# A change to a kernel

A Trainium2 kernel in raw Bass. Each change is traced through the code before it is run; then its result is given, and at the end why.

## The inputs

From the reference program:

~~~python
kernel_name = 'mk_perceiver_d2_seqx_r8_4ee57b'
~~~

The reference program's inputs, by name, type and shape:

~~~text
x: float32 [16, 64, 256]
ctx_512: float32 [16, 128, 64]
L0_xattn_Wq: float32 [2048, 256]
L0_xattn_w_kc_q: float32 [16, 128, 192]
L0_xattn_w_kc_kv: float32 [16, 128, 64]
L0_xattn_W_qr: float32 [16, 192, 64]
L0_xattn_W_kr: float32 [16, 64, 64]
L0_xattn_Wo: float32 [256, 2048]
L0_attn_c_attn_w: float32 [256, 768]
L0_attn_c_attn_b: float32 [768]
L0_attn_c_proj_w: float32 [256, 256]
L0_attn_c_proj_b: float32 [256]
L0_attn_cam_gate: float32 [128]
L0_attn_cam_w0: float32 [1]
L0_attn_cam_w1: float32 [1]
L0_ffn_w_gate: float32 [1024, 256]
L0_ffn_w_up: float32 [1024, 256]
L0_ffn_w_down: float32 [256, 1024]
L0_ffn_ln_weight: float32 [1024]
L1_xattn_Wq: float32 [2048, 256]
L1_xattn_w_kc_q: float32 [16, 128, 192]
L1_xattn_w_kc_kv: float32 [16, 128, 64]
L1_xattn_W_qr: float32 [16, 192, 64]
L1_xattn_W_kr: float32 [16, 64, 64]
L1_xattn_Wo: float32 [256, 2048]
L1_attn_W_Q: float32 [16, 256, 128]
L1_attn_b_Q: float32 [16, 128]
L1_attn_W_K: float32 [16, 256, 128]
L1_attn_b_K: float32 [16, 128]
L1_attn_W_V: float32 [16, 256, 128]
L1_attn_b_V: float32 [16, 128]
L1_attn_W_O: float32 [16, 128, 256]
L1_attn_b_O: float32 [256]
L1_ffn_w_gating: float32 [2, 256, 1024]
L1_ffn_w_linear: float32 [1024, 256]
~~~

## The kernel

This version passes the check below. Parts that the changes do not touch are left out, as marked.

~~~python
from contextlib import ExitStack
import numpy as np
import concourse.bass as bass
from concourse import mybir
ALU = mybir.AluOpType
ACT = mybir.ActivationFunctionType
AX = mybir.AxisListType
F32 = mybir.dt.float32
F16 = mybir.dt.float16
BF16 = mybir.dt.bfloat16
F8 = mybir.dt.float8e4
P = 128
B, S, D = 16, 64, 256
L, DC, DCQ, R, K = 128, 64, 192, 64, 128
H = 16
PAIRS = H // 2
TILES = B * S // P
CC = D // P
TH = TILES // 2
# ... lines 20 to 38 left out
        mm = nc.tensor.matmul(out, lhs, rhs, start=(n == 0), stop=(n == last))
# ... lines 40 to 42 left out
def normalise_steps(nc, g, tag, banks=None, store=None, groups=((0, TH), (TH, TILES)), sem=None):
    m = g.m
    sem = sem or g.sem
# ... lines 46 to 61 left out
        rows = slice(*groups[q])
# ... lines 63 to 71 left out
        rows = slice(*groups[q])
# ... lines 73 to 76 left out
        rows = slice(*groups[q])
# ... lines 78 to 80 left out
    def scale(dve, q):
        dve.wait_ge(rstd_done, q + 1)
        for t in range(*groups[q]):
            nc.vector.tensor_scalar(m.all_xn[:, t, :], m.x[:, t, :], m.all_moments[:, t, 0:1],
                                    m.all_rstd[:, t:t + 1], ALU.subtract, ALU.mult).then_inc(normed, 1)
# ... lines 86 to 93 left out
    def high(act, k):
# ... lines 95 to 97 left out
        else:
            nc.scalar.activation(m.xt_hi[:, :, 2 * k:2 * k + 2, :], turn[k], ACT.Copy).then_inc(hi_done, 1)
    def low(dve, k):
        dve.wait_ge(hi_done, k + 1)
        nc.vector.tensor_tensor(m.xt_lo[:, :, 2 * k:2 * k + 2, :], turn[k],
                                m.xt_hi[:, :, 2 * k:2 * k + 2, :], ALU.subtract).then_inc(lo_done, 1)
# ... lines 104 to 119 left out
    def scalar(act):
        for k in range(TWOS):
            high(act, k)
# ... lines 123 to 125 left out
    ln.rstd, ln.transpose, ln.high, ln.low = rstd, transpose, high, low
# ... lines 127 to 129 left out
def rotate_keys_steps(nc, g, own):
    m, a = g.m, g.a
    kv = own.enter_context(nc.sbuf_tensor("kv", [P, B, DC], F32))
    crossed = own.enter_context(nc.sbuf_tensor("kv_crossed", [P, B, DC], F32))
# ... lines 134 to 139 left out
    def gpsimd(pool):
        hd = DC // 2
        cos = m.kcos[:].unsqueeze(1).broadcast_to([P, B, DC])
        sin = m.ksin[:].unsqueeze(1).broadcast_to([P, B, DC])
        pool.wait_ge(kv_loaded, 48)
        for out, first, table in ((m.kv2[:, :, 0, :], kv[:], cos),
                                  (crossed[:, :, 0:hd], kv[:, :, hd:DC], sin[:, :, 0:hd]),
                                  (crossed[:, :, hd:DC], kv[:, :, 0:hd], sin[:, :, hd:DC])):
# ... lines 148 to 153 left out
    bank = [g.bank[k][:] for k in (6, 7)]
# ... lines 155 to 162 left out
    def scalar(act, groups):
        for q in groups:
            act.wait_ge(kv_turned, q + 1)
            nc.scalar.activation(m.kvt_hi[:, 4 * q:4 * q + 4, :],
                                 bank[q % 2].rearrange("p (b l) -> p b l", b=4), ACT.Copy).then_inc(kv_hi, 1)
    def vector(dve, groups):
        for q in groups:
            dve.wait_ge(kv_hi, q + 1)
            nc.vector.tensor_tensor(m.kvt_lo[:, 4 * q:4 * q + 4, :],
                                    bank[q % 2].rearrange("p (b l) -> p b l", b=4),
                                    m.kvt_hi[:, 4 * q:4 * q + 4, :], ALU.subtract).then_inc(kv_lo, 1)
# ... lines 174 to 179 left out
def latent_query_steps(nc, g, tag, done, first_bank, products=1):
# ... lines 181 to 183 left out
    def high(act, n, u, half):
        act.wait_ge(done, products * (2 * n + half + 1))
        src = g.bank[first_bank + half][:].rearrange("p (b s) -> p b s", b=BH)
        for e in range(2):
            nc.scalar.activation(m.q_stack[0:HD, half * BH:(half + 1) * BH, 2 * n + e, :],
                                 src[e * HD:(e + 1) * HD], ACT.Copy).then_inc(hi_done, 1)
    def low(dve, n, u, half):
        dve.wait_ge(hi_done, 2 * (2 * n + half) + 2)
        src = g.bank[first_bank + half][:].rearrange("p (b s) -> p b s", b=BH)
        for e in range(2):
            at = (slice(half * BH, (half + 1) * BH), 2 * n + e)
            nc.vector.tensor_tensor(m.q_stack[HD:P, at[0], at[1], :], src[e * HD:(e + 1) * HD],
                                    m.q_stack[0:HD, at[0], at[1], :], ALU.subtract).then_inc(lo_done, 1)
    lat = Fields()
    lat.high, lat.low, lat.hi_done, lat.lo_done = high, low, hi_done, lo_done
    return lat
def prepare_attention_weights(nc, g, own):
# ... lines 201 to 214 left out
    def split(pool):
# ... lines 216 to 218 left out
        nc.gpsimd.tensor_tensor(out=m.attn_w_lo[:], in0=raw[:], in1=m.attn_w_hi[:],
                                op=ALU.subtract).then_inc(stepped, 1)
# ... lines 221 to 226 left out
def ternary_weight_steps(nc, g, own):
# ... lines 228 to 233 left out
    bank = g.bank[5][:, 0:3]
# ... lines 235 to 249 left out
    def round_weights(pool):
        count = [0]
        def after(ins):
            count[0] += 1
            ins.then_inc(stepped, 1)
# ... lines 255 to 266 left out
def cross_project_plain(nc, g):
    m, a = g.m, g.a
    Q2 = DCQ // 2
    with ExitStack() as own:
        def sb(name, shape, dt):
            return own.enter_context(nc.sbuf_tensor(name, shape, dt))
        wq, wkr, wkv, wo = m.wq, m.wkr, m.wkv, m.wo
        wkcq = [sb(f"wkcq{u}", [Q2, 2, 2, K], F32) for u in range(2)]
        wqr = [sb(f"wqr{u}", [R, 2, DCQ], F32) for u in range(2)]
        fold_a = sb("fold_a", [Q2, 2, 2, DC], F32)
        fold_b = sb("fold_b", [P, 2, DC], F32)
# ... lines 278 to 280 left out
        a_done, a_kept = g.sem("p0_a_done"), g.sem("p0_a_kept")
# ... lines 282 to 285 left out
        lat = latent_query_steps(nc, g, "p0", q_done, 4)
        bank_a = g.bank[0][0:Q2, 0:4 * DC].rearrange("p (h c d) -> p h c d", h=2, c=2)
        bank_b = g.bank[1][:, 0:2 * DC].rearrange("p (h d) -> p h d", h=2)
        bank_m = g.bank[2][:, 0:CC * P].rearrange("p (c n) -> p c n", c=CC)
        bank_o = g.bank[3][:, 0:D]
        LOADS = 6
# ... lines 292 to 307 left out
        def _(sp):
            x_in = a["x"].rearrange("(t p) d -> p t d", p=P)
            for n in range(PAIRS):
# ... lines 311 to 313 left out
                for dst, name in ((wqr, "l0_wqr"), (wkr, "l0_wkr"), (wkcq, "l0_wkcq"), (wq, "l0_wq"),
# ... lines 315 to 327 left out
        def _(pe):
            def multiply_a(n, u, trips):
                pe.wait_ge(loaded[u], 16 * LOADS * trips)
                wait(pe, a_kept, n)
                for h in range(2):
                    for c in range(2):
                        mm = nc.tensor.matmul(bank_a[:, h, c, :], wqr[u][:, h, c * Q2:(c + 1) * Q2],
                                              wkr[u][:, h, :], start=True, stop=True)
                mm.then_inc(a_done, 1)
            def multiply_o(n, u):
                wait(pe, o_kept, n)
                for h in range(2):
                    mm = nc.tensor.matmul(bank_o[h * DC:(h + 1) * DC, :], wkv[u][:, h, :],
                                          wo[u][:, h, :], start=True, stop=True)
                mm.then_inc(o_done, 1)
            def multiply_b(n, u):
                pe.wait_ge(a_kept, n + 1)
# ... lines 345 to 349 left out
            def multiply_m(n, u):
                pe.wait_ge(b_kept, n + 1)
                wait(pe, m_lo, n)
                for c in range(CC):
                    for h in range(2):
                        mm = nc.tensor.matmul(bank_m[:, c, h * DC:(h + 1) * DC],
                                              wq[u][:, h, c * P:(c + 1) * P], fold_b[:, h, :],
# ... lines 357 to 368 left out
            def step(n, u, i, more):
# ... lines 370 to 379 left out
                if later(n):
                    multiply_a(n + 2, u, i + 2)
# ... lines 382 to 384 left out
            multiply_a(0, 0, 1)
# ... lines 386 to 391 left out
            multiply_a(1, 1, 1)
            pair_loop(step)
        @block.scalar
        def _(act):
            def keep_a(n):
                act.wait_ge(a_done, n + 1)
                wait(act, b_done, n)
                nc.scalar.activation(fold_a[:], bank_a, ACT.Copy).then_inc(a_kept, 1)
            def keep_o(n):
                act.wait_ge(o_done, n + 1)
                nc.scalar.activation(m.out_hi[:, n, :], bank_o, ACT.Copy).then_inc(o_high, 1)
            def keep_b(n):
                act.wait_ge(b_done, n + 1)
                wait(act, m_done, n)
                nc.scalar.activation(fold_b[:], bank_b, ACT.Copy).then_inc(b_kept, 1)
            def keep_m(n, u):
                act.wait_ge(m_done, n + 1)
                wait(act, q_done, 2 * (n - 1))
                nc.scalar.activation(fold_hi[u][:], bank_m, ACT.Copy).then_inc(m_hi, 1)
            def step(n, u, i, more):
# ... lines 412 to 414 left out
                lat.high(act, n, u, 0)
                if isinstance(n, int) and n == 0:
                    for k in (2, 3):
                        ln.high(act, k)
# ... lines 419 to 423 left out
                lat.high(act, n, u, 1)
# ... lines 425 to 430 left out
            for k in (0, 1):
                ln.high(act, k)
# ... lines 433 to 435 left out
        def _(dve):
            def keep_m(n, u):
                dve.wait_ge(m_hi, n + 1)
                nc.vector.tensor_tensor(fold_lo[u][:], bank_m, fold_hi[u][:],
                                        ALU.subtract).then_inc(m_lo, 1)
            def keep_o(n):
                dve.wait_ge(o_high, n + 1)
                nc.vector.tensor_tensor(m.out_lo[:, n, :], bank_o, m.out_hi[:, n, :],
                                        ALU.subtract).then_inc(o_kept, 1)
# ... lines 445 to 465 left out
def cross_attention(nc, g, tag, weights=None):
    m = g.m
    HP = PAIRS // 2
    with ExitStack() as own:
        def sb(name, shape, dt):
            return own.enter_context(nc.sbuf_tensor(f"{tag}_{name}", shape, dt))
        probs = [sb(f"probs{u}", [P, PAIRS, L], F32) for u in range(2)]
        probs_t = [sb(f"probs_t{u}", [P, PAIRS, P], F32) for u in range(2)]
        keys = [sb(f"keys{u}", [P, DC], F32) for u in range(2)]
# ... lines 475 to 498 left out
        def _(pe):
# ... lines 500 to 515 left out
            def mix(b, u):
# ... lines 517 to 519 left out
                for e in range(2):
                    mm = nc.tensor.matmul(mix_view[e * DC:(e + 1) * DC], keys[u][:],
# ... lines 522 to 569 left out
        def _(act):
# ... lines 571 to 578 left out
            def step(i, v, head, middle, tail):
                for u in range(2):
# ... lines 581 to 583 left out
                    if middle:
                        act.wait_ge(mixed, b + 1)
                        wait(act, out_done, i - 2)
                        nc.scalar.activation(ctx_hi[1 - v][:, :, u, :], mix_view, ACT.Copy).then_inc(mix_high, 1)
                    if head:
                        exponentials(j, u, 1)
                    if middle and not head:
                        ln.high(act, u)
# ... lines 592 to 618 left out
        def _(dve):
# ... lines 620 to 624 left out
            def keep_low(b, w, u):
                dve.wait_ge(mix_high, b + 1)
                nc.vector.tensor_tensor(ctx_lo[w][:, :, u, :], mix_view, ctx_hi[w][:, :, u, :],
                                        ALU.subtract).then_inc(mix_kept, 1)
# ... lines 629 to 676 left out
def self_attention_cam(nc, g, ln, inputs, prep):
# ... lines 678 to 680 left out
    with ExitStack() as own:
        def sb(name, shape, dt=F32):
            return own.enter_context(nc.sbuf_tensor(f"sa_{name}", shape, dt))
# ... lines 684 to 815 left out
        def _(act):
# ... lines 817 to 824 left out
            def softmax_norm(w, t):
                act.wait_ge(inverted[w], t + 1)
                nc.scalar.activation(probs[w][:], probs[w][:], ACT.Copy, scale=inverse[w][:]).then_inc(normed[w], 1)
            for i in range(STEPS):
                if i:
# ... lines 830 to 832 left out
                    nc.scalar.activation(probs_t[:, turns(i), :], turn_bank[:, turns(i), :],
                                         ACT.Copy).then_inc(turn_kept, 1)
# ... lines 835 to 848 left out
                if i == 2:
                    for k in (2, 3):
                        ln.high(act, k)
                if has(i - 3):
# ... lines 853 to 855 left out
                    nc.scalar.activation(ctx_t[:], mix_bank, ACT.Copy).then_inc(mix_kept, 1)
# ... lines 857 to 928 left out
def ternary_input_steps(nc, g, own):
    m = g.m
    def sb(name, shape, dt=F32):
        return own.enter_context(nc.sbuf_tensor(f"tx_{name}", shape, dt))
# ... lines 933 to 938 left out
        rows = slice(2 * p, 2 * p + 2)
# ... lines 940 to 942 left out
        dve.drain()
        for t in (2 * p, 2 * p + 1):
            nc.vector.bn_aggr(m.all_moments[:, t, :], m.all_stats[:, t, :])
        dve.drain()
        nc.vector.tensor_scalar(m.all_var[:, rows], m.all_moments[:, rows, 1], LN_EPS, None,
                                ALU.add).then_inc(moments_done, 1)
    def rstd(pool, p):
        rows = slice(2 * p, 2 * p + 2)
        pool.wait_ge(moments_done, p + 1)
        nc.gpsimd.tensor_tensor(out=m.all_rstd[:, rows], in0=m.all_var[:, rows],
                                in1=m.minus_half[:].broadcast_to([P, 2]), op=ALU.pow).then_inc(rstd_done, 1)
    def quantise(dve, p):
        rows = slice(2 * p, 2 * p + 2)
        dve.wait_ge(rstd_done, p + 1)
        for t in (2 * p, 2 * p + 1):
            nc.vector.tensor_scalar(m.all_xn[:, t, :], m.x[:, t, :], m.all_moments[:, t, 0:1],
                                    m.all_rstd[:, t:t + 1], ALU.subtract, ALU.mult)
        dve.drain()
        nc.vector.tensor_reduce(step_size[:, rows], m.all_xn[:, rows, :], AX.X, ALU.max, apply_absolute_value=True)
        dve.drain()
        nc.vector.tensor_scalar(step_size[:, rows], step_size[:, rows], QUANT_EPS, 1.0 / QUANT_MAX, ALU.max, ALU.mult)
        dve.drain()
        nc.vector.reciprocal(x_inv[:, rows], step_size[:, rows])
        nc.vector.tensor_scalar(gate_scale[:, rows], step_size[:, rows], m.ffn_mean[:, 0:1], None, ALU.mult)
        nc.vector.tensor_scalar(up_scale[:, rows], step_size[:, rows], m.ffn_mean[:, 1:2], None, ALU.mult)
        dve.drain()
        for e, t in enumerate((2 * p, 2 * p + 1)):
            nc.vector.tensor_scalar(rounded[:, e, :], m.all_xn[:, t, :], x_inv[:, t:t + 1], ROUND,
                                    ALU.mult, ALU.add)
        nc.vector.tensor_scalar(up_full[:, rows], up_scale[:, rows], QUANT_MAX, None, ALU.mult)
        nc.vector.scalar_tensor_tensor(square_scale[:, rows], up_scale[:, rows], 1.0 / FFN, up_scale[:, rows],
                                       ALU.mult, ALU.mult)
        dve.drain()
        nc.vector.tensor_scalar(x_int[:, rows, :], rounded[:], ROUND, QUANT_MAX,
                                ALU.subtract, ALU.min).then_inc(ready, 1)
    inputs = Fields()
    inputs.statistics, inputs.rstd, inputs.quantise, inputs.ready = statistics, rstd, quantise, ready
    inputs.x_int, inputs.gate_scale, inputs.up_scale = x_int, gate_scale, up_scale
    inputs.up_full, inputs.square_scale = up_full, square_scale
    return inputs
A_PARTS = ((0, 0, 96, 0, 0), (0, 96, 32, 1, 0), (1, 0, 64, 1, 32), (1, 64, 64, 2, 0),
# ... lines 984 to 1035 stand in the diff
def ternary_ffn(nc, g, inputs):
    m = g.m
    FT, FH, PAIRS_X = FFN // P, FFN // 2, TILES // 2
    with ExitStack() as own:
        def sb(name, shape, dt=F32):
            return own.enter_context(nc.sbuf_tensor(f"tf_{name}", shape, dt))
        x_t = sb("x_t", [P, CC, TILES, P], BF16)
        gate = [sb(f"gate{u}", [P, 2, FH]) for u in range(2)]
        h = [sb(f"h{u}", [P, FFN]) for u in range(2)]
        hw = [sb(f"hw{u}", [P, FFN]) for u in range(2)]
        square = sb("square", [P, FFN])
        h_int = [sb(f"h_int{u}", [P, FFN], BF16) for u in range(2)]
        h_t = [sb(f"h_t{u}", [P, FT, P], BF16) for u in range(2)]
        squares, mean_sq, rms = sb("squares", [P, TILES]), sb("mean_sq", [P, TILES]), sb("rms", [P, TILES])
        largest, h_max, h_inv = sb("largest", [P, TILES]), sb("h_max", [P, TILES]), sb("h_inv", [P, TILES])
        h_scale, down_scale = sb("h_scale", [P, TILES]), sb("down_scale", [P, TILES])
        magic = sb("magic", [P, 1])
        x_turned, x_kept = g.sem("tf_x_turned"), g.sem("tf_x_kept")
        gated, upped, silued = g.sem("tf_gated"), g.sem("tf_upped"), g.sem("tf_silued")
        multiplied, squared, mean_done = g.sem("tf_multiplied"), g.sem("tf_squared"), g.sem("tf_mean")
        rms_done, weighted, scaled = g.sem("tf_rms"), g.sem("tf_weighted"), g.sem("tf_scaled")
        rounded, filled = g.sem("tf_rounded"), g.sem("tf_filled")
        h_ready, h_turned, h_kept = g.sem("tf_h_ready"), g.sem("tf_h_turned"), g.sem("tf_h_kept")
        down_done, added = g.sem("tf_down"), g.sem("tf_added")
        gate_bank, up_bank = [g.bank[0][:], g.bank[1][:]], [g.bank[2][:], g.bank[3][:]]
        h_bank = g.bank[5][:].bitcast(BF16).rearrange("p (c n) -> p c n", c=FT)
        x_bank = [g.bank[k][:].bitcast(BF16)[:, 0:2 * CC * P].rearrange("p (c t n) -> p c t n", c=CC, t=2)
                  for k in (4, 5, 4, 4)]
        down_bank = [g.bank[6][:, 0:D], g.bank[7][:, 0:D]]
        first, ln = first_quad_steps(nc, g), g.ln1
# ... lines 1066 to 1072 stand in the diff
        def _(sp):
            for u in range(2):
                load_rotary_pair(nc, g, sp, u, u)
        @block.gpsimd
        def _(pool):
            nc.gpsimd.memset(magic[:], ROUND).then_inc(filled, 1)
            inputs.rstd(pool, PAIRS_X - 1)
            first.gpsimd(pool)
            for t in range(TILES):
                pool.wait_ge(multiplied, 2 * t + 2)
                wait(pool, h_ready, t - 1)
                nc.gpsimd.tensor_tensor(out=hw[t % 2][:], in0=h[t % 2][:], in1=m.ln_weight[:],
                                        op=ALU.mult).then_inc(weighted, 1)
                pool.wait_ge(mean_done, t + 1)
                nc.gpsimd.tensor_tensor(out=rms[:, t:t + 1], in0=mean_sq[:, t:t + 1], in1=m.minus_half[:],
                                        op=ALU.pow).then_inc(rms_done, 1)
            for q in range(2):
                ln.rstd(pool, q)
        @block.tensor
        def _(pe):
            def turn_x(p):
                pe.wait_ge(inputs.ready, p + 1)
                wait(pe, x_kept, 1 if p == 2 else p if p == 3 else 0)
                for t in range(2):
                    for c in range(CC):
                        mm = nc.tensor.transpose(x_bank[p][:, c, t, :],
                                                 inputs.x_int[:, 2 * p + t, c * P:(c + 1) * P], m.ident_h[:])
                mm.then_inc(x_turned, 1)
            def gate_up(t, q):
                pe.wait_ge(x_kept, t // 2 + 1)
                cols = slice(q * FH, (q + 1) * FH)
                wait(pe, silued, 2 * (t - 1) + q + 1)
                accumulate(nc, gate_bank[q], [(x_t[:, c, t, :], m.ffn_w[0][:, c, cols])
                                              for c in range(CC)]).then_inc(gated, 1)
                wait(pe, multiplied, 2 * (t - 1) + q + 1)
                accumulate(nc, up_bank[q], [(x_t[:, c, t, :], m.ffn_w[1][:, c, cols])
                                            for c in range(CC)]).then_inc(upped, 1)
            def down(t):
                pe.wait_ge(h_kept, t + 1)
                wait(pe, added, t - 1)
                accumulate(nc, down_bank[t % 2], [(h_t[t % 2][:, c, :], m.ffn_w[2][:, c, :])
                                                  for c in range(FT)]).then_inc(down_done, 1)
# ... lines 1115 to 1124 left out
            for i in range(STEPS):
# ... lines 1126 to 1135 left out
                if i in FOLDS:
                    pe.wait_ge(x_kept, PAIRS_X)
                    first.tensor(pe, FOLDS[i])
        @block.scalar
        def _(act):
            def keep_x(p):
                act.wait_ge(x_turned, p + 1)
                nc.scalar.activation(x_t[:, :, 2 * p:2 * p + 2, :], x_bank[p], ACT.Copy).then_inc(x_kept, 1)
# ... lines 1144 to 1158 left out
            def keep_h(t):
                act.wait_ge(h_turned, t + 1)
                wait(act, down_done, t - 1)
                nc.scalar.activation(h_t[t % 2][:], h_bank, ACT.Copy).then_inc(h_kept, 1)
# ... lines 1163 to 1165 left out
            for i in range(STEPS):
# ... lines 1167 to 1178 left out
                if i in FOLDS:
                    first.scalar(act, FOLDS[i])
        @block.vector
        def _(dve):
# ... lines 1183 to 1210 left out
            def integers(t):
                dve.wait_ge(rounded, t + 1)
                wait(dve, h_turned, t - 1)
                nc.vector.tensor_scalar(h_int[t % 2][:], hw[t % 2][:], ROUND, QUANT_MAX,
                                        ALU.subtract, ALU.min).then_inc(h_ready, 1)
# ... lines 1216 to 1220 left out
            for i in range(STEPS):
# ... lines 1222 to 1241 left out
                if i in FOLDS:
                    first.vector(dve, FOLDS[i])
                if i == TILES:
                    ln.count(dve, 0)
                if i == TILES + 1:
                    dve.wait_ge(added, TILES - 2)
                    for t in range(1, TH):
                        ln.count(dve, t)
                    for t in range(TH):
                        ln.aggregate(dve, t)
                    ln.variance(dve, 0)
                    for t in (TH, TH + 1):
                        ln.count(dve, t)
                        ln.aggregate(dve, t)
def load_rotary_pair(nc, g, eng, n, u):
    load_large_fold(nc, g, eng, n, u)
    load_small_fold(nc, g, eng, n, u)
    load_output_fold(nc, g, eng, n, u)
def load_large_fold(nc, g, eng, n, u):
    for dst, name in ((g.m.wq, "l1_wq"), (g.m.wkcq1, "l1_wkcq")):
        eng.dma_start(dst[u][:], g.a[name][n]).then_inc(g.r1_large[u], 16)
def load_small_fold(nc, g, eng, n, u):
    for dst, name in ((g.m.wqr1, "l1_wqr"), (g.m.wkr, "l1_wkr")):
        eng.dma_start(dst[u][:], g.a[name][n]).then_inc(g.r1_small[u], 16)
def load_output_fold(nc, g, eng, n, u):
    for dst, name in ((g.m.wkv, "l1_wkv"), (g.m.wo, "l1_wo")):
        eng.dma_start(dst[u][:], g.a[name][n]).then_inc(g.r1_output[u], 16)
def cross_project_rotary(nc, g):
    m, a = g.m, g.a
    QUADS, NCH, HALF = PAIRS // 2, 3, DCQ // 2
    UNITS = 2 * QUADS
    ORDER = (0, 2, 1)
    with ExitStack() as own:
        def sb(name, shape, dt=F32):
            return own.enter_context(nc.sbuf_tensor(f"r1_{name}", shape, dt))
        wq, wkcq, wqr, wkr, wkv, wo = m.wq, m.wkcq1, m.wqr1, m.wkr, m.wkv, m.wo
        big_hi = [m.big_hi0, sb("big_hi1", [P, CC, 2, NCH * P], F16)]
        big_lo = [m.big_lo0, sb("big_lo1", [P, CC, 2, NCH * P], F16)]
        fold_outer = [m.fold_outer0, sb("fold_outer1", [P, 2, 2, P])]
        fold_inner = [m.fold_inner0, sb("fold_inner1", [P, 2, DC])]
        times_a = [sb(f"times_a{r}", [P, 2, TH * P]) for r in range(2)]
        times_b = [sb(f"times_b{r}", [P, 2, TH * P]) for r in range(2)]
        turned = [sb(f"turned{r}", [P, 2, TH * P]) for r in range(3)]
        table_a, table_b = sb("table_a", [P, NCH, 2, S]), sb("table_b", [P, NCH, 2, S])
# ... lines 1286 to 1298 stand in the diff
        ln = g.ln1
        block = own.enter_context(nc.Block())
        STEPS = NCH * UNITS
        PER_QUAD = 2 * NCH
        @block.gpsimd
        def _(pool):
            ln.rstd(pool, 2)
            nc.gpsimd.memset(fold_outer[1][:], 0.0).then_inc(cleared, 1)
            for k in range(STEPS):
                pool.wait_ge(multiplied, 2 * k + 2)
                wait(pool, folded, k - 2)
                nc.gpsimd.tensor_tensor(out=turned[k % 3][:], in0=times_a[k % 2][:], in1=times_b[k % 2][:],
                                        op=ALU.add).then_inc(rotated, 1)
                at = k - (STEPS - PER_QUAD)
                if 0 <= at < 2:
                    split_rotary_low(nc, g, pool, at, at)
                elif at >= 2:
                    split_output_low(nc, g, pool, at - 2)
        @block.sync
        def _(sp):
            sp.dma_start(table_a[:], a["qtable_a"]).then_inc(tables, 16)
            sp.dma_start(table_b[:], a["qtable_b"]).then_inc(tables, 16)
            for quad in range(1, QUADS):
                for e in range(2):
                    wait(sp, g_done, 2 * (quad - 2) + e + 1)
                    load_large_fold(nc, g, sp, 2 * quad + e, e)
                wait(sp, a_done, quad - 1)
                for e in range(2):
                    load_small_fold(nc, g, sp, 2 * quad + e, e)
                sp.wait_ge(o_done, quad)
                for e in range(2):
                    load_output_fold(nc, g, sp, 2 * quad + e, e)
                if quad == 2:
                    load_rotary_attention(nc, g, sp)
            for n in (2, 3):
                sp.wait_ge(g.ra_split, n - 1)
                sp.dma_start(m.ra_raw[n % 2][:], a["l1_attn_w"][n]).then_inc(g.ra_loaded[n % 2], 16)
        @block.tensor
# ... lines 1337 to 1342 stand in the diff
                        mm = nc.tensor.matmul(g_bank[c][:, :, h, :], wq[e][:, h, c * P:(c + 1) * P],
# ... lines 1344 to 1359 stand in the diff
                    pe.wait_ge(g.r1_output[e], 16 * LOADS * (quad + 1))
                    for h in range(2):
                        mm = nc.tensor.matmul(o_bank[h * DC:(h + 1) * DC, e, :], wkv[e][:, h, :],
                                              wo[e][:, h, :], start=True, stop=True)
                mm.then_inc(o_done, 1)
            def big(k, w):
                unit, c = k // NCH, ORDER[k % NCH]
                quad, half = unit // 2, unit % 2
                if quad == 0 and k % NCH == 0 and w == 0:
                    pe.wait_ge(ln.ready, (half + 1) * ln.ready_count // 2)
                if half == 0 and k % NCH == 0 and w == 0:
                    wait(pe, g_lo, 2 * quad)
                index = 2 * k + w
                wait(pe, multiplied, index - 2)
                factors = []
                for q in range(CC):
                    xs = [x[:, q, half * TH:(half + 1) * TH, :] for x in (m.xt_hi, m.xt_lo)]
                    ws = [t[quad % 2][:, q, w, c * P:(c + 1) * P] for t in (big_hi, big_lo)]
                    factors += split_factors(*ws, *xs)
                accumulate(nc, big_bank[index % 3], factors).then_inc(big_done, 1)
# ... lines 1380 to 1385 stand in the diff
                if c == 1:
                    for w in range(2):
                        for e in range(2):
                            rows, cols = slice(e * HD, (e + 1) * HD), slice((1 - e) * HD, (2 - e) * HD)
                            mm = nc.tensor.matmul(latent_bank[e][cols, :], fold_inner[v][rows, w, :],
                                                  turned[k % 3][rows, w, :], start=False, stop=(w == 1),
                                                  skip_group_check=True)
                    mm.then_inc(folded, 1)
                else:
                    e = c // 2
                    wait(pe, q_lo, 4 * unit - 2 + 2 * e)
                    for w in range(2):
                        mm = nc.tensor.matmul(latent_bank[e][:], fold_outer[v][:, w, e, :], turned[k % 3][:, w, :],
                                              start=(w == 0), stop=(w == 1))
                    mm.then_inc(folded, 1)
# ... lines 1401 to 1406 stand in the diff
                if k == 0:
                    ln.transpose(pe, 2)
                if k >= 2:
                    fold(k - 2)
                big(k, 1)
                if k == 0:
                    ln.transpose(pe, 3)
                if quad + 1 < QUADS:
# ... lines 1415 to 1421 stand in the diff
                fold(k)
        @block.scalar
        def _(act):
            def keep_g(quad, e):
                act.wait_ge(g_done, 2 * (quad - 1) + e + 1)
                wait(act, big_done, 2 * PER_QUAD * (quad - 1))
                for c in range(CC):
# ... lines 1429 to 1445 stand in the diff
            def high(unit, side):
                act.wait_ge(folded, NCH * (unit + 1))
                n, half = 2 * (unit // 2) + side, unit % 2
                src = latent_bank[side][:].rearrange("p (b s) -> p b s", b=BH)
                for e in range(2):
                    nc.scalar.activation(m.q_stack[0:HD, half * BH:(half + 1) * BH, 2 * n + e, :],
                                         src[e * HD:(e + 1) * HD], ACT.Copy).then_inc(q_hi, 1)
            ln.high(act, 0)
            ln.high(act, 1)
# ... lines 1455 to 1460 stand in the diff
                    for side in range(2):
                        high(k // NCH - 1, side)
                if quad + 1 < QUADS:
                    if place in (0, 2):
                        keep_g(quad + 1, place // 2)
                    if place == 3:
                        keep_a(quad + 1)
                    if place == 5:
                        keep_o(quad + 1)
                at = k - (STEPS - PER_QUAD)
                if 0 <= at < 2:
                    split_rotary_high(nc, g, act, at, at, 1)
                elif at >= 2:
                    split_output_high(nc, g, act, at - 2)
            for side in range(2):
                high(UNITS - 1, side)
        @block.vector
        def _(dve):
            def keep_g(quad, e):
                n = 2 * (quad - 1) + e
                at = slice(e * DCQ, (e + 1) * DCQ)
                for c in range(CC):
                    dve.wait_ge(g_hi, CC * n + c + 1)
                    lo, hi = (t[quad % 2][:, c, :, at].rearrange("p w (h f) -> p w h f", h=2)
                              for t in (big_lo, big_hi))
                    ins = nc.vector.tensor_tensor(lo, g_bank[c], hi, ALU.subtract)
                ins.then_inc(g_lo, 1)
            def keep_o(quad):
                dve.wait_ge(o_high, quad + 1)
                pairs = slice(2 * quad, 2 * quad + 2)
                nc.vector.tensor_tensor(m.out_lo[:, pairs, :], o_bank, m.out_hi[:, pairs, :],
                                        ALU.subtract).then_inc(o_kept, 1)
            def rotate(k, w):
                c = ORDER[k % NCH]
                index = 2 * k + w
                dve.wait_ge(big_done, index + 1)
                wait(dve, rotated, k - 1)
                src = big_bank[index % 3].rearrange("p (b s) -> p b s", b=BH).unsqueeze(1)\
                    .broadcast_to([P, 2, BH, S])
                nc.vector.tensor_tensor(
                    (times_a, times_b)[w][k % 2][:].rearrange("p t (b s) -> p t b s", b=BH), src,
                    (table_a, table_b)[w][:, c].unsqueeze(2).broadcast_to([P, 2, BH, S]),
                    ALU.mult).then_inc(multiplied, 1)
            def low(unit, side):
                n, half = 2 * (unit // 2) + side, unit % 2
                dve.wait_ge(q_hi, 2 * (2 * unit + side) + 2)
                src = latent_bank[side][:].rearrange("p (b s) -> p b s", b=BH)
                for e in range(2):
                    at = (slice(half * BH, (half + 1) * BH), 2 * n + e)
                    nc.vector.tensor_tensor(m.q_stack[HD:P, at[0], at[1], :], src[e * HD:(e + 1) * HD],
                                            m.q_stack[0:HD, at[0], at[1], :], ALU.subtract).then_inc(q_lo, 1)
# ... lines 1512 to 1519 left out
            for k in range(STEPS):
# ... lines 1521 to 1525 left out
                if place % NCH == 1 and k >= NCH:
                    low(k // NCH - 1, 0)
                rotate(k, 1)
                if place % NCH == 1 and k >= NCH:
                    low(k // NCH - 1, 1)
# ... lines 1531 to 1534 left out
            for side in range(2):
                low(UNITS - 1, side)
# ... lines 1537 to 1547 left out
def split_output_high(nc, g, act, q):
    m, heads = g.m, slice(q * (H // 4), (q + 1) * (H // 4))
    act.wait_ge(g.ra_wo_loaded, 16)
    nc.scalar.activation(m.ra_wo_hi[:, heads, :], m.ra_wo[:, heads, :], ACT.Copy).then_inc(g.ra_wo_high, 1)
def split_output_low(nc, g, pool, q):
    m, heads = g.m, slice(q * (H // 4), (q + 1) * (H // 4))
    pool.wait_ge(g.ra_wo_high, q + 1)
    nc.gpsimd.tensor_tensor(out=m.ra_wo_lo[:, heads, :], in0=m.ra_wo[:, heads, :], in1=m.ra_wo_hi[:, heads, :],
                            op=ALU.subtract).then_inc(g.ra_wo_low, 1)
def split_rotary_high(nc, g, act, n, f, trips):
    m = g.m
    act.wait_ge(g.ra_loaded[f % 2], 16 * trips)
    nc.scalar.activation(m.ra_w_hi[f][:], m.ra_raw[f % 2][:], ACT.Copy).then_inc(g.ra_w_high, 1)
def split_rotary_low(nc, g, pool, n, f):
    m = g.m
    pool.wait_ge(g.ra_w_high, n + 1)
    nc.gpsimd.tensor_tensor(out=m.ra_w_lo[f][:], in0=m.ra_raw[f % 2][:], in1=m.ra_w_hi[f][:],
                            op=ALU.subtract).then_inc(g.ra_split, 1)
def gated_ffn_steps(nc, g, own):
    m, a = g.m, g.a
    FT = FFN // P
    def sb(name, shape, dt=F32):
        return own.enter_context(nc.sbuf_tensor(f"gf_{name}", shape, dt))
# ... lines 1571 to 1585 left out
    def store_x8(turn, k):
        return nc.scalar.activation(x8[:, :, 2 * k:2 * k + 2, :], turn, ACT.Copy, saturate=False)
# ... lines 1588 to 1634 left out
        at = slice(q * QUARTER, (q + 1) * QUARTER)
# ... lines 1636 to 1638 left out
    def cast_quarter(act, k, q):
        at = slice(q * QUARTER, (q + 1) * QUARTER)
        act.wait_ge(clamped, 4 * k + q + 1)
        nc.scalar.activation(all_w8[:, k, at], m.gf_raw[:, k, at], ACT.Copy, saturate=False).then_inc(cast, 1)
# ... lines 1643 to 1649 left out
    def keep_up(act, t, q):
        act.wait_ge(upped, 2 * t + q + 1)
        wait(act, multiplied, 2 * (t - 2) + q + 1)
        nc.scalar.activation(up[t % 2][:, q, :], up_bank[q], ACT.Copy).then_inc(up_kept, 1)
# ... lines 1654 to 1657 left out
    def scalar(act, i):
# ... lines 1659 to 1662 left out
        if has(i, 3):
# ... lines 1664 to 1666 left out
            nc.scalar.activation(down[t % 2][:], down_bank, ACT.Copy).then_inc(down_kept, 1)
# ... lines 1668 to 1702 left out
def self_attention_rotary(nc, g, ln):
# ... lines 1704 to 1707 left out
    with ExitStack() as own:
        def sb(name, shape, dt=F32):
            return own.enter_context(nc.sbuf_tensor(f"ra_{name}", shape, dt))
# ... lines 1711 to 1732 left out
        turned, turn_kept, cleared = g.sem("ra_turned"), g.sem("ra_turn_kept"), g.sem("ra_cleared")
# ... lines 1734 to 1782 left out
        def _(pool):
            nc.gpsimd.memset(probs_t[:], 0.0).then_inc(cleared, 1)
# ... lines 1785 to 1910 left out
        def _(act):
            def step(n, f, i, half):
# ... lines 1913 to 1917 left out
                if isinstance(n, int) and n == UNITS:
                    for k in range(2):
                        ffn.ln.high(act, k)
                if mix:
                    act.wait_ge(turned, n - 1)
                    wait(act, mixed, n - 2)
                    if isinstance(n, int) and n == 2:
                        act.wait_ge(cleared, 1)
                    for b in range(2):
                        at = slice(b * HD, (b + 1) * HD)
                        ins = nc.scalar.activation(probs_t[at, :, b, :], turn_bank[at].rearrange("p (a s) -> p a s", a=TH), ACT.Copy)
                    ins.then_inc(turn_kept, 1)
                if isinstance(n, int) and n == UNITS + 1:
                    ffn.keep_up(act, 0, 0)
                if score:
                    act.wait_ge(maxed, n)
                    wait(act, turned, n - 2)
                    for t in range(TH):
                        ins = nc.scalar.activation(probs[1 - e][:, t, :], masked[1 - e][:, t, :], ACT.Exp,
                                                   bias=neg_max[1 - e][:, t:t + 1], scale=-1.0,
                                                   accum_out=total[1 - e][:, t:t + 1])
                    ins.then_inc(exped, 1)
                if project:
                    act.wait_ge(v_done, n + 1)
                    wait(act, mixed, n - 3)
                    nc.scalar.activation(v_sb[f][:], v_bank, ACT.Copy).then_inc(v_kept, 1)
# ... lines 1944 to 1949 left out
                if isinstance(n, int) and n == 1:
                    for k in (2, 3):
                        ln.high(act, k)
# ... lines 1953 to 1958 left out
            for i in range(1, ffn.steps):
                ffn.scalar(act, i)
                if i == 2:
                    for k in (2, 3):
                        ffn.ln.high(act, k)
        @block.vector
        def _(dve):
            def rope(n, e, trips, k):
# ... lines 1967 to 1971 left out
                for dst, lo, out_lo, table, rows in (
                        (direct[e][k], 0, 0, cos, P), (crossed[k], HD, 0, sin, HD),
                        (crossed[k], 0, HD, sin, HD)):
                    ins = nc.vector.scalar_tensor_tensor(
# ... lines 1976 to 1979 left out
                ins.then_inc(crossing, 1)
            def step(n, f, i, half):
# ... lines 1982 to 2018 left out
                if mix:
                    dve.wait_ge(z_high, n - 1)
                    nc.vector.scalar_tensor_tensor(z_lo[e][:].rearrange("p t n -> p (t n)"), mix_bank,
                                                   v_bias[e][:], z_hi[e][:].rearrange("p t n -> p (t n)"),
                                                   ALU.add, ALU.subtract).then_inc(mix_kept, 1)
# ... lines 2024 to 2040 left out
def build_program(nc, a):
    with ExitStack() as ctx:
        def sb(name, shape, dt=F32):
            return ctx.enter_context(nc.sbuf_tensor(name, shape, dt))
        bank = [ctx.enter_context(nc.psum_tensor(f"bank{k}", [P, 512], F32)) for k in range(8)]
# ... lines 2046 to 2048 left out
        m.kcos, m.ksin = sb("kcos_sb", [P, DC]), sb("ksin_sb", [P, DC])
        m.ident, m.ident_h = sb("ident_sb", [P, P]), sb("ident_h_sb", [P, P], BF16)
        m.minus_half = sb("minus_half", [P, 1])
        m.kv2 = sb("kv2", [P, B, 2, DC])
# ... lines 2053 to 2056 left out
        m.wq = [sb(f"wq{u}", [P, 2, D]) for u in range(2)]
        m.wkr = [sb(f"wkr{u}", [R, 2, DC]) for u in range(2)]
        m.wkv = [sb(f"wkv{u}", [P, 2, DC]) for u in range(2)]
        m.wo = [sb(f"wo{u}", [P, 2, D]) for u in range(2)]
        m.wkcq1 = [sb(f"wkcq1{u}", [P, 2, DCQ]) for u in range(2)]
        m.wqr1 = [sb(f"wqr1{u}", [R, 2, DCQ]) for u in range(2)]
        g = Fields()
        g.m, g.a, g.bank = m, a, bank
        layer_sems = []
        def sem(name):
            layer_sems.append(nc.alloc_semaphore(name=name))
            return layer_sems[-1]
        g.sem = sem
        g.fixed = g.sem("fixed")
        m.big_hi0, m.big_lo0 = sb("big_hi0", [P, CC, 2, 3 * P], F16), sb("big_lo0", [P, CC, 2, 3 * P], F16)
        m.fold_outer0, m.fold_inner0 = sb("fold_outer0", [P, 2, 2, P]), sb("fold_inner0", [P, 2, DC])
        g.ln1 = normalise_steps(nc, g, "ln1", groups=((0, TH), (TH, TILES - 1), (TILES - 1, TILES)),
                                sem=lambda name: ctx.enter_context(nc.semaphore(name)))
        g.r1_large, g.r1_small, g.r1_output = ([ctx.enter_context(nc.semaphore(f"r1_{n}_loaded{u}")) for u in range(2)]
# ... lines 2076 to 2083 left out
        with ExitStack() as layer:
            def lb(name, shape, dt=F32):
                return layer.enter_context(nc.sbuf_tensor(f"l0_{name}", shape, dt))
# ... lines 2087 to 2123 left out
def shape_tables():
# ... lines 2125 to 2127 left out
    half = DC // 2
    block = np.arange(P) // S
    pair_mask = np.where(block[:, None] == block[None, :], 0.0, -1e30).astype(np.float32)
    kv = np.repeat(angles(L, DC), 2, axis=1)
    ksin = np.sin(kv)
    ksin[:, :half] *= -1.0
    first = np.arange(2 * DCQ) % (DCQ // 2)
    second = first + DCQ // 2
    q = np.repeat(angles(S, DCQ), 2, axis=1)
# ... lines 2137 to 2153 left out
def laid_out(inputs):
# ... lines 2155 to 2162 left out
    put("l0_wkcq", w["w_kc_q"].reshape(*n2, K, 2, DCQ // 2).transpose(0, 4, 1, 3, 2))
    put("l0_wqr", w["W_qr"].reshape(*n2, DCQ, R).transpose(0, 3, 1, 2))
    put("l0_wkr", w["W_kr"].reshape(*n2, DC, R).transpose(0, 3, 1, 2))
    put("l0_wkv", w["w_kc_kv"].reshape(*n2, K, DC).transpose(0, 2, 1, 3))
# ... lines 2167 to 2182 left out
    put("l1_wkcq", w["w_kc_q"].reshape(*n2, K, DCQ).transpose(0, 2, 1, 3))
    put("l1_wqr", w["W_qr"].reshape(*n2, DCQ, R).transpose(0, 3, 1, 2))
    put("l1_wkr", w["W_kr"].reshape(*n2, DC, R).transpose(0, 3, 1, 2))
    put("l1_wkv", w["w_kc_kv"].reshape(*n2, K, DC).transpose(0, 2, 1, 3))
# ... lines 2187 to 2211 left out
~~~

## The check

Each version is built for the chip and then run in the instruction-level simulator with its race detector on. The run must end, and the outputs must be finite and agree with the reference within bounds. A version can fail by a data race, a semaphore race, a deadlock, NaN or inf, wrong values, a read of memory that it has not written, or a refusal by the build. The simulator fills memory that was never written with NaN and refuses most reads of bytes that still belong to an earlier tile.

## Change 1, to the kernel above

~~~diff
--- before.py
+++ after.py
@@ -984,52 +984,28 @@
            (2, 0, 32, 2, 64), (2, 32, 32, 3, 0), (2, 64, 64, 3, 32))
 KEPT = ((0, 0, 96, 0), (0, 96, 32, 1), (2, 0, 32, 0), (2, 32, 32, 1), (2, 64, 64, 1))
 def first_quad_steps(nc, g):
-    m, HALF = g.m, DCQ // 2
-    LARGE = {0: (0, 0), 1: (0, 1), 2: (1, 0), 4: (1, 1)}
+    m, LOADS = g.m, 2
     done, high, kept = g.sem("r0_done"), g.sem("r0_high"), g.sem("r0_kept")
-    cleared = g.sem("r0_cleared")
-    LOADS = 2
-    flat = g.bank[4][:, 0:2 * DCQ]
-    big_bank = flat.rearrange("p (w h f) -> p w h f", w=2, h=2)
-    small_bank = flat.rearrange("p (w c d) -> p w c d", w=2, c=3)
+    bank = g.bank[4][:, 0:2 * DCQ].rearrange("p (w h f) -> p w h f", w=2, h=2)
     def at(t, k):
-        e, c = LARGE[k]
+        e, c = k // CC, k % CC
         return t[:, c, :, e * DCQ:(e + 1) * DCQ].rearrange("p w (h f) -> p w h f", h=2)
     def gpsimd(pool):
-        nc.gpsimd.memset(m.fold_outer0[:], 0.0).then_inc(cleared, 1)
+        nc.gpsimd.memset(m.fold_outer0[:], 0.0)
     def tensor(pe, k):
+        e, c = k // CC, k % CC
+        pe.wait_ge(g.r1_large[e], 16 * LOADS)
         wait(pe, kept, k)
-        if k in LARGE:
-            e, c = LARGE[k]
-            pe.wait_ge(g.r1_large[e], 16 * LOADS)
-            for h in range(2):
-                mm = nc.tensor.matmul(big_bank[:, :, h, :], m.wq[e][:, h, c * P:(c + 1) * P],
-                                      m.wkcq1[e][:, h, :].rearrange("p (w f) -> p w f", w=2),
-                                      start=True, stop=True)
-        else:
-            for e in range(2):
-                pe.wait_ge(g.r1_small[e], 16 * LOADS)
-            for w in range(2):
-                for c, p0, rows, h, f0 in A_PARTS:
-                    f = w * HALF + f0
-                    mm = nc.tensor.matmul(small_bank[p0:p0 + rows, w, c, :], m.wqr1[h // 2][:, h % 2, f:f + rows],
-                                          m.wkr[h // 2][:, h % 2, :], start=True, stop=True)
+        for h in range(2):
+            mm = nc.tensor.matmul(bank[:, :, h, :], m.wq[e][:, h, c * P:(c + 1) * P],
+                                  m.wkcq1[e][:, h, :].rearrange("p (w f) -> p w f", w=2), start=True, stop=True)
         mm.then_inc(done, 1)
     def scalar(act, k):
         act.wait_ge(done, k + 1)
-        if k in LARGE:
-            nc.scalar.activation(at(m.big_hi0, k), big_bank, ACT.Copy).then_inc(high, 1)
-        else:
-            act.wait_ge(cleared, 1)
-            nc.scalar.activation(m.fold_inner0[:], small_bank[:, :, 1, :], ACT.Copy)
-            for c, p0, rows, side in KEPT:
-                ins = nc.scalar.activation(m.fold_outer0[p0:p0 + rows, :, c // 2, side * DC:(side + 1) * DC],
-                                           small_bank[p0:p0 + rows, :, c, :], ACT.Copy)
-            ins.then_inc(kept, 1)
+        nc.scalar.activation(at(m.big_hi0, k), bank, ACT.Copy).then_inc(high, 1)
     def vector(dve, k):
-        if k in LARGE:
-            dve.wait_ge(high, k + 1 - (k > 3))
-            nc.vector.tensor_tensor(at(m.big_lo0, k), big_bank, at(m.big_hi0, k), ALU.subtract).then_inc(kept, 1)
+        dve.wait_ge(high, k + 1)
+        nc.vector.tensor_tensor(at(m.big_lo0, k), bank, at(m.big_hi0, k), ALU.subtract).then_inc(kept, 1)
     quad = Fields()
     quad.gpsimd, quad.tensor, quad.scalar, quad.vector = gpsimd, tensor, scalar, vector
     return quad
@@ -1066,7 +1042,7 @@
         block = own.enter_context(nc.Block())
         STEPS = TILES + 3
         TURNS = {1: 2, 3: 3}
-        FOLDS = {4: 0, 5: 1, 6: 2, 7: 3, 8: 4}
+        FOLDS = {4: 0, 5: 1, 6: 2, 7: 3}
         def has(t):
             return 0 <= t < TILES
         @block.sync
@@ -1286,13 +1262,15 @@
         tables, cleared = g.sem("r1_tables"), g.sem("r1_cleared")
         g_done, g_hi, g_lo = g.sem("r1_g_done"), g.sem("r1_g_hi"), g.sem("r1_g_lo")
         a_done, a_kept = g.sem("r1_a_done"), g.sem("r1_a_kept")
+        first_done, first_kept = g.sem("r1_first_done"), g.sem("r1_first_kept")
         o_done, o_high, o_kept = g.sem("r1_o_done"), g.sem("r1_o_high"), g.sem("r1_o_kept")
         big_done, multiplied, rotated = g.sem("r1_big_done"), g.sem("r1_multiplied"), g.sem("r1_rotated")
         folded = g.sem("r1_folded")
         q_hi, q_lo = g.sem("r1_q_hi"), g.sem("r1_q_lo")
         big_bank = [g.bank[k][:] for k in (0, 1, 2)]
         g_bank = [g.bank[3 + c][:, 0:2 * DCQ].rearrange("p (w h f) -> p w h f", w=2, h=2) for c in range(CC)]
-        a_bank = g.bank[5][:, 0:2 * NCH * DC].rearrange("p (w c d) -> p w c d", w=2, c=NCH)
+        a_bank, first_bank = (g.bank[k][:, 0:2 * NCH * DC].rearrange("p (w c d) -> p w c d", w=2, c=NCH)
+                              for k in (5, 4))
         o_bank = g.bank[5][:].rearrange("p (e n) -> p e n", e=2)
         latent_bank = [g.bank[6], g.bank[7]]
         LOADS, HD = 2, P // 2
@@ -1337,6 +1315,8 @@
         def _(pe):
             def multiply_g(quad, e):
                 pe.wait_ge(g.r1_large[e], 16 * LOADS * (quad + 1))
+                if quad == 1 and e == 0:
+                    pe.wait_ge(first_kept, 1)
                 wait(pe, g_lo, 2 * (quad - 1) + e)
                 for c in range(CC):
                     for h in range(2):
@@ -1344,16 +1324,16 @@
                                               wkcq[e][:, h, :].rearrange("p (w f) -> p w f", w=2),
                                               start=True, stop=True)
                 mm.then_inc(g_done, 1)
-            def multiply_a(quad):
+            def multiply_a(quad, bank, done):
                 for e in range(2):
                     pe.wait_ge(g.r1_small[e], 16 * LOADS * (quad + 1))
                 wait(pe, o_kept, quad)
                 for w in range(2):
                     for c, p0, rows, h, f0 in A_PARTS:
                         at = w * HALF + f0
-                        mm = nc.tensor.matmul(a_bank[p0:p0 + rows, w, c, :], wqr[h // 2][:, h % 2, at:at + rows],
+                        mm = nc.tensor.matmul(bank[p0:p0 + rows, w, c, :], wqr[h // 2][:, h % 2, at:at + rows],
                                               wkr[h // 2][:, h % 2, :], start=True, stop=True)
-                mm.then_inc(a_done, 1)
+                mm.then_inc(done, 1)
             def multiply_o(quad):
                 wait(pe, a_kept, quad)
                 for e in range(2):
@@ -1380,6 +1360,8 @@
             def fold(k):
                 unit, c = k // NCH, ORDER[k % NCH]
                 v = unit // 2 % 2
+                if k == 0:
+                    pe.wait_ge(first_kept, 1)
                 if unit % 2 == 0 and k % NCH == 0:
                     wait(pe, a_kept, unit // 2)
                 pe.wait_ge(rotated, k + 1)
@@ -1401,6 +1383,7 @@
             ln.transpose(pe, 0)
             multiply_o(0)
             ln.transpose(pe, 1)
+            multiply_a(0, first_bank, first_done)
             for k in range(STEPS):
                 quad, place = k // PER_QUAD, k % PER_QUAD
                 big(k, 0)
@@ -1415,7 +1398,7 @@
                     if place in (0, 2):
                         multiply_g(quad + 1, place // 2)
                     if place == 3:
-                        multiply_a(quad + 1)
+                        multiply_a(quad + 1, a_bank, a_done)
                     if place == 5:
                         multiply_o(quad + 1)
             for k in (STEPS - 2, STEPS - 1):
@@ -1429,17 +1412,19 @@
                     nc.scalar.activation(
                         big_hi[quad % 2][:, c, :, e * DCQ:(e + 1) * DCQ].rearrange("p w (h f) -> p w h f", h=2),
                         g_bank[c], ACT.Copy).then_inc(g_hi, 1)
+            def copy_a(quad, bank, kept):
+                v = quad % 2
+                nc.scalar.activation(fold_inner[v][:], bank[:, :, 1, :], ACT.Copy)
+                for c, p0, rows, side in KEPT:
+                    e = nc.scalar.activation(fold_outer[v][p0:p0 + rows, :, c // 2, side * DC:(side + 1) * DC],
+                                             bank[p0:p0 + rows, :, c, :], ACT.Copy)
+                e.then_inc(kept, 1)
             def keep_a(quad):
-                v = quad % 2
                 act.wait_ge(a_done, quad)
                 wait(act, folded, PER_QUAD * (quad - 1))
                 if quad == 1:
                     act.wait_ge(cleared, 1)
-                nc.scalar.activation(fold_inner[v][:], a_bank[:, :, 1, :], ACT.Copy)
-                for c, p0, rows, side in KEPT:
-                    e = nc.scalar.activation(fold_outer[v][p0:p0 + rows, :, c // 2, side * DC:(side + 1) * DC],
-                                             a_bank[p0:p0 + rows, :, c, :], ACT.Copy)
-                e.then_inc(a_kept, 1)
+                copy_a(quad, a_bank, a_kept)
             def keep_o(quad):
                 act.wait_ge(o_done, quad + 1)
                 nc.scalar.activation(m.out_hi[:, 2 * quad:2 * quad + 2, :], o_bank, ACT.Copy).then_inc(o_high, 1)
@@ -1455,6 +1440,8 @@
             keep_o(0)
             ln.high(act, 2)
             ln.high(act, 3)
+            act.wait_ge(first_done, 1)
+            copy_a(0, first_bank, first_kept)
             for k in range(STEPS):
                 quad, place = k // PER_QUAD, k % PER_QUAD
                 if place % NCH == 1 and k >= NCH:
~~~

### Trace

1. The diff, hunk by hunk.
- `first_quad_steps`: the small-fold step (old k = 3) goes, with `cleared`, `small_bank` and the `r1_small` wait. What remains is four large steps on bank 4 with semaphores `r0_done`, `r0_high`, `r0_kept`. The memset of `fold_outer0` loses its increment.
- `FOLDS` becomes {4: 0, 5: 1, 6: 2, 7: 3}.
- `cross_project_rotary` gains `first_done`, `first_kept` and `first_bank` (bank 4, 384 fp32 columns).
- `multiply_g`: a wait on `first_kept` at quad 1, e = 0.
- `multiply_a` takes a bank and a semaphore. `fold(0)` waits for `first_kept`.
- The tensor queue gains `multiply_a(0, first_bank, first_done)` after `ln.transpose(pe, 1)`. The loop call passes `a_bank, a_done`.
- The scalar queue gains `copy_a`, called by `keep_a` and once for quad 0 after `ln.high(act, 3)`.

2. Counts in `first_quad_steps`. For k = 0..3, (e, c) is (0,0), (0,1), (1,0), (1,1), the same four pairs as the old `LARGE`. ACT waits `done` k+1 and increments `high`; DVE waits `high, k + 1` and increments `kept`; PE for k waits `kept` k. For k = 3 that is `kept` 3, given by DVE for k = 0, 1, 2. The old `- (k > 3)` correction belonged to the removed step. The chain closes.

3. The removed block took these waits with it: `pe.wait_ge(g.r1_small[e], 16 * LOADS)` and `act.wait_ge(cleared, 1)`. The memset of `fold_outer0` is now a Pool write in the FFN block, and ACT writes its diagonal parts in the next block. The order rests on the boundary between the two `nc.Block()` bodies, as it does for `big_hi0`, written in one and read in the other. The `r1_small` wait is another matter: is there any other wait on `r1_small` in `ternary_ffn`? In the printed lines, the SP loads are `load_rotary_pair(nc, g, sp, u, u)` for u = 0, 1, each giving 2 × 16 = 32 on `r1_small[u]`, and none of the changed or printed lines there waits for them. This is followed in step 6.

4. Bank 4 in the new block. `multiply_a(0)` writes it, ACT copies it and increments `first_kept`, and `multiply_g(1, 0)`, the first user of `g_bank[1]` (bank 4), waits `first_kept` 1. That reuse closes. Whether `ln.transpose(pe, 1)` puts its turn in bank 4 depends on the default banks in left-out lines; no verdict is drawn from it. Width: 2 × 3 × 64 × 4 = 1536 bytes, within the 2 KiB bank.

5. Could the new waits deadlock? ACT reaches the `first_done` wait after `ln.high(act, 3)`, which needs `ln.transpose(pe, 3)`. PE issues `multiply_a(0)`, `big(0, 0)`, transpose 2, `big(0, 1)`, transpose 3, and only then `multiply_g(1, 0)` with its `first_kept` wait. Nothing before transpose 3 needs `first_kept`. `fold(0)` comes at k = 2, later still. `wait(pe, o_kept, 0)` asks for nothing. No cycle here. For quad 1, `keep_a` still waits `a_done` 1, `a_kept` still counts 1, 2, 3 for quads 1..3, and `multiply_o(0)` still precedes. `fold` at units 2, 4, 6 waits `a_kept` 1, 2, 3. These counts still agree.

6. Who else writes the operands of the moved matmuls? They read `wqr[h // 2]` and `wkr[h // 2]`, that is `m.wqr1[0..1]` and `m.wkr[0..1]`. The sync queue of this block, printed whole, runs for quad = 1:
- `wait(sp, g_done, 2 * (quad - 2) + e + 1)`: thresholds -1 and 0, so no hold; the large loads for n = 2 and 3 go out. Their old contents were consumed in the FFN block, so those are ordered.
- `wait(sp, a_done, quad - 1)`: threshold 0, so no hold.
- `load_small_fold(nc, g, sp, 2 * quad + e, e)`: DMAs of `l1_wqr[2]`, `l1_wqr[3]`, `l1_wkr[2]`, `l1_wkr[3]` into `wqr1[0]`, `wqr1[1]`, `wkr[0]`, `wkr[1]`.

Does anything make these DMAs wait for `multiply_a(0)`? It increments `first_done`, and SP waits on neither `first_done` nor `first_kept` anywhere. `sp.wait_ge(o_done, quad)` stands after the small loads, and `multiply_o(0)` precedes `multiply_a(0)` on PE in any case. So the DMA writes of quad 1's weights and the PE reads of quad 0's weights on the same SBUF bytes have no order. SP starts them at the head of the block, while PE must first get through transposes 0 and 1 and `multiply_o(0)`, so the overwrite is also likely to land first.

In the version before, the threshold 0 was sound because quad 0's small fold was finished in the FFN block. For quad 2 the threshold is `a_done` 1, given by `multiply_a(1, ...)`, which is sound; quad 3 uses 2 likewise. Only the first trip is open.

7. The same gap touches the semaphore. `pe.wait_ge(g.r1_small[e], 16 * LOADS * (quad + 1))` at quad 0 asks for 32. The quad 0 loads raise it by 32 and the unheld quad 1 loads raise the same semaphore by another 32. SP has no printed wait on `r1_small` between the pairs. The Trainium skill's page on DMA warns about two DMAs in flight that share a semaphore, and says that a queue does not order two DMAs' writes. The second pair also overwrites the first pair's destination without a completion wait. Whether the end of the block drains DMAs is not printed; the read against the overwrite in step 6 holds either way.

8. Remaining places. `copy_a(0)` writes `fold_inner0` and `fold_outer0`, first read by `fold(2)` and `fold(0)`, both after `first_kept`. ACT is a strict FIFO by the skill, and the increment is on the last activation. The five `KEPT` copies read partitions 0:96, 96:128, 0:32, 32:64 and 64:128 of bank 4, all written by `A_PARTS`. The operands are legal: ACT reads PSUM and writes fp32 SBUF. No second fault here.

9. Weighing. Certain on every schedule: SP's small loads for quad 1 into `wqr1` and `wkr` are unordered with the moved PE reads. Possible beside it: wrong values if nothing were detected. With the race detector on, the forecast is a data race on the small weight buffers.

Verdict before the run: it fails with a data race (chance of passing: 4 in 100).

### Result

The version failed with a data race.

~~~text
RaceCondition: Single-core race (core 0)
WRITE(wqr10) without proper synchronization with prior op READ(wqr10) which is PE instruction #1422, but this WRITE is only synchronized with PE instructions through #1409. The current op is SDMA packets on HWDGE queue of SP (qSPDynamicHW) engines 0,1,2,3,4,5,6,7,8,9,10,11,12,13,14,15 (#86 on engine 0).
Prior Instruction I-4275 :  PE Matmult wait:S[r1_small_loaded1]>=32 out=[dt.float32@bank4_set:[[512, 96], [1, 64]]] in=[dt.float32@wkr0_set:[[128, 64], [1, 64]], dt.float32@wqr10_set:[[384, 64], [1, 96]]] start_tensor_calc=True stop_tensor_calc=True tile_size=(64, 128) tile_position=(0, 0) 
Current Instruction I-4199 :  SP DMACopy out=[dt.float32@wqr10_set:[[384, 64], [1, 384]]] in=[dt.float32@l1_wqr_dram_set+49152:[[384, 64], [1, 384]]] queue=qSPDynamicHW mode=Copy oob_is_err=True cce_op=AluOpType.bypass single_packet=False ant_dge_precooked=False  update:S[r1_small_loaded0]+=16
~~~

## Trying a fix

Step 6 found this fault. I-4199 is SP's quad 1 load into `wqr10` (offset 49152 is `l1_wqr[2]`); I-4275, PE #1422, is a matmul of the moved `multiply_a(0, ...)` reading it. SP's ordering reaches only PE #1409. SP must wait for `first_done`.

~~~diff
--- before.py
+++ after.py
@@ -1301,4 +1301,5 @@
                     wait(sp, g_done, 2 * (quad - 2) + e + 1)
                     load_large_fold(nc, g, sp, 2 * quad + e, e)
+                sp.wait_ge(first_done, 1)
                 wait(sp, a_done, quad - 1)
                 for e in range(2):
~~~

`first_done` follows the last matmul of quad 0, so the overwrites of both buffers come after all its reads, and the second increments of `r1_small` come after PE's waits for 32. No printed line before that matmul needs a later SP load, so no deadlock is expected. The remaining risks are a left-out turn bank meeting bank 4 and the uncounted memset of `fold_outer0`, which rests on the block boundary; both look small. Chance of passing: 88 in 100.

The patched version passed the check.

The pass confirms that `sp.wait_ge(first_done, 1)` closes the race without a deadlock; the patched version was not run on a chip. The patch cures the fault and keeps the moved fold. At quad 1 it holds the small loads, and the SP work queued behind them, until `multiply_a(0, ...)` is done; at quads 2 and 3 it holds nothing. The forecast's turn-bank risk rested on left-out lines. The printed lines show no other place to mend.

## Why change 1 failed

The rule is the code's: a reload must wait for the buffer's last reader. Before the change, quad 0's small fold ended in the FFN block, so the block boundary stood between its reads and the reload, and a threshold of 0 was enough. On a chip, unordered engines and DMA could give the fold quad 1's weights; not run.

The trace in hindsight. The forecast was right, by the true cause. Step 6 decided it: threshold 0 at quad 1, and no SP wait on `first_done`.

Step 6's side guess that the overwrite would likely land first is not borne out: in the reported run the read is the prior op. Step 4 left the bank of `ln.transpose(pe, 1)` to left-out lines, and step 3 leaned on the block boundary; the pass contradicts neither. In the patched version the wait holds the reload until `multiply_a(0, ...)` is done, hence past its waits for 32.

To carry over. When a buffer's reader moves later, into another block or within one, check each reload of that buffer that the reader may now meet, above all a first-trip wait whose threshold is 0 because the reader used to be finished already.
